# A change to a kernel

A Trainium2 kernel in raw Bass. Each change is traced through the code before it is run; then its result is given, and at the end why.

## The inputs

From the reference program:

~~~python
kernel_name = 'mk_cond_seq_d1_seqx_r4_e9ce3f'
~~~

The reference program's inputs, by name, type and shape:

~~~text
x: float32 [2, 1024, 288]
cond_1152: float32 [2, 288]
L0_cond_w_adaln: float32 [288, 1728]
L0_cond_b_adaln: float32 [1728]
L0_cond_w_qkv: float32 [288, 864]
L0_cond_b_qkv: float32 [864]
L0_cond_w_proj: float32 [288, 288]
L0_cond_b_proj: float32 [288]
L0_cond_w_gate: float32 [288, 4]
L0_cond_w1: float32 [4, 288, 1152]
L0_cond_b1: float32 [4, 1152]
L0_cond_w2: float32 [4, 1152, 288]
L0_cond_b2: float32 [4, 288]
~~~

## The kernel

This version passes the check below. Parts that the changes do not touch are left out, as marked.

~~~python
import math
from contextlib import ExitStack
import concourse.bass as bass
from concourse import mybir
ALU = mybir.AluOpType
ACT = mybir.ActivationFunctionType
AX = mybir.AxisListType
F32 = mybir.dt.float32
F32R = mybir.dt.float32r
F16 = mybir.dt.float16
I32 = mybir.dt.int32
U32 = mybir.dt.uint32
P = 128
B, N, C = 2, 1024, 288
T = B * N
NT = T // P
NH, HD = 16, 18
# ... lines 18 to 20 left out
NG = NH // GH
GG = B * NG
GC = GH * HD
HALF = N // 2
KT = N // P
# ... lines 26 to 53 left out
def split_weights(eng, hi, lo, raw, done):
# ... lines 55 to 58 left out
    for i, q in enumerate((1, 3)):
        s = slice(q * HP, q * HP + REM)
# ... lines 61 to 68 left out
def rounds(*stages, extra=None):
    for r in range(min(0, *(d for d, _ in stages)), NT + max(d for d, _ in stages)):
# ... lines 71 to 75 left out
def build_kernel(nc, x, cond, w_adaln, b_adaln, w_qkv, b_qkv, w_proj, b_proj, w_gate, w1, b1, w2, b2, out):
    outer = ExitStack()
    def sb(stack, name, shape, dt=F32):
        return stack.enter_context(nc.sbuf_tensor(name, shape, dt))
    def far(stack, name, shape, dt=F32):
        return stack.enter_context(nc.sbuf_tensor(name, shape, dt, side="right"))
    def pb(stack, name, shape, dt=F32):
        return stack.enter_context(nc.psum_tensor(name, shape, dt))
    def sem(stack, name):
        return stack.enter_context(nc.semaphore(name))
# ... lines 86 to 126 left out
class OutputTiles:
    BUFS = 4
    def __init__(self, sb, sem, stack, o_dram):
        self.o_dram = o_dram
        self.tiles = sb(stack, "o_in", [P, self.BUFS, 3 * P])
        self.stored = [sem(stack, f"out_st{i}") for i in range(2)]
        self.loaded = [sem(stack, f"o_ld{i}") for i in range(self.BUFS)]
    def load(self, sp, t):
        b, half, qt = t // KT, (t % KT) // QT, t % QT
# ... lines 136 to 143 left out
class LateWeights:
# ... lines 145 to 167 left out
    def projection_weights(self, far, stack, heads):
        words = far(stack, "wp", [P, B * 5 * C], F32R)
# ... lines 170 to 173 left out
        self.wg = far(stack, "wg", [P, 3, HP])
        self.bp_raw = far(stack, "bp_raw", [2 * HP, C])
        self.bp = far(stack, "bp", [2 * HP, B, C], F32R)
        self.ones = far(stack, "ones", [2 * HP, P], F32R)
# ... lines 178 to 203 left out
    def store_expert_biases(self, eng):
        eng.wait_ge(self.tail_ld, 48)
        eng.wait_ge(self.eb_ok, 2)
        for e in range(NE):
            s = slice(e * HT, (e + 1) * HT)
# ... lines 209 to 213 left out
    def load_tail_chunk(self, eng, i):
        c = slice(i * C, (i + 1) * C)
# ... lines 216 to 226 left out
    def store_tail_chunk(self, eng, i):
        c = slice(i * C, (i + 1) * C)
# ... lines 229 to 262 left out
    def load_piece(self, eng, e, i):
# ... lines 264 to 267 left out
        if i < 3:
            c = slice(i * self.PIECE, (i + 1) * self.PIECE)
# ... lines 270 to 274 left out
        else:
            r = slice((i - 3) * self.PIECE, (i - 2) * self.PIECE)
            eng.dma_start(buf[:, :, 0:C], self.w2[e, r].rearrange("(k p) n -> p k n", p=P))\
               .then_inc(self.piece_ld[i % 2], 16)
    def piece(self, e, i):
        (w1s, w2s), raw = self.places[e], self.raw(e, i)
        if i < 3:
            c = slice(i * self.PIECE, (i + 1) * self.PIECE)
            hi, lo = (w[:, :, c] for w in w1s)
        else:
            r = slice(3 * (i - 3), 3 * (i - 2))
# ... lines 286 to 290 left out
    def piece_high(self, act, e, i):
        raw, hi, _ = self.piece(e, i)
# ... lines 293 to 299 left out
    def split_piece(self, pool, e, i):
        raw, hi, _ = self.piece(e, i)
# ... lines 302 to 310 left out
def split_set(eng, wqk, raw, i, steps=range(4), done=0):
    wqk_hi, wqk_lo, _, w_ld, w_split, _ = wqk
# ... lines 313 to 315 left out
    for step in steps:
# ... lines 317 to 321 left out
        else:
            q = (1, 3)[step - 2]
            r = slice(q * HP, q * HP + REM)
# ... lines 325 to 327 left out
class HeadParts:
    Q_LO, Q_HI, K_HI, K_LO = range(4)
    BLOCK = 64
    MAX_ROW = 3 * HD
    STACKS = 3
    def __init__(self, nc, sb, sem, stack, x_hi, x_lo, wqk):
        self.nc, self.x, self.wqk = nc, (x_hi, x_lo), wqk
        self.parts = [sb(stack, f"parts{i}", [P, 4, 2, HALF], F32R) for i in range(2)]
        self.wqk_raw = f32(self.parts[1][:].rearrange("p a b n -> p (a b n)"))[:, 0:6 * C]\
            .rearrange("p (k a n) -> p k a n", k=3, a=2)
        self.stacks = [sb(stack, f"stack{i}", [P, 2, 2, 2, HALF], F32R) for i in range(2)]
        self.proj_f = sb(stack, "proj_f", [P, HALF])
        self.proj_mm = sem(stack, "proj_mm")
        self.proj_ok = sem(stack, "proj_ok")
        self.parts_ok = sem(stack, "parts_ok")
        self.ones_ok = sem(stack, "stack_ones_ok")
        self.stack_ld = [sem(stack, f"stack_ld{h}") for h in range(GH)]
# ... lines 345 to 354 left out
    def ones_rows(self, pool, i):
        for hh in range(2):
            s = slice(hh * self.BLOCK + HP, (hh + 1) * self.BLOCK)
            pool.memset(f32(self.stacks[i][s, :, 1]), 1.0).then_inc(self.ones_ok, 1)
            pool.wait_ge(self.ones_ok, 2 * i + hh + 1)
    def products(self, n, bank, some=slice(0, len(PRODUCTS))):
        _, half, at, width, _, _ = self.unit(n)
        nc, tok = self.nc, (n // len(BATCH_UNITS)) * N + half * HALF
        for i, (xs, xk, ws, wk) in list(enumerate(PRODUCTS))[some]:
            mm = nc.tensor.matmul(bank[0:width], self.wqk[ws][:, wk, at:at + width], self.x[xs][:, xk, tok:tok + HALF],
                                  start=(i == 0), stop=(i == 6))
        return mm
    def multiply(self, n, bank):
        self.products(n, bank[:]).then_inc(self.proj_mm, 1)
    def bias(self, n):
        kind, _, _, width, _, _ = self.unit(n)
        return self.wqk[2][0:width, kind:kind + 1]
    def high(self, act, n, bank):
        _, _, _, width, hi, _ = self.unit(n)
        act.wait_ge(self.proj_mm, n + 1)
        self.nc.scalar.activation(hi, bank[0:width], ACT.Identity, bias=self.bias(n))
    def whole(self, act, n, bank):
# ... lines 377 to 379 left out
        self.nc.scalar.activation(self.proj_f[0:width], bank[0:width], ACT.Identity, bias=self.bias(n))\
            .then_inc(self.proj_ok, 1)
    def low(self, pool, n):
        _, _, _, width, hi, lo = self.unit(n)
        pool.wait_ge(self.proj_ok, n + 1)
        pool.tensor_tensor(lo, self.proj_f[0:width], f32(hi), ALU.subtract).then_inc(self.parts_ok, 1)
    def load_stack(self, eng, g, some=range(GH)):
# ... lines 387 to 389 left out
        for h in some:
# ... lines 391 to 393 left out
            for q, (first, second) in enumerate(kinds):
                row = (h % 2) * self.BLOCK + q * HD
                dst = f32(self.stacks[g % self.STACKS][row:row + HD, h // 2])
                if head < 14:
                    r = slice(head % 7 * HD, head % 7 * HD + HD)
# ... lines 399 to 401 left out
                else:
                    for a, high in enumerate((first == self.Q_HI, second == self.K_HI)):
                        r = slice((2 * a + head - 14) * HD, (2 * a + head - 13) * HD)
# ... lines 405 to 407 left out
def setup(nc, sb, pb, sem, xt, cond, w_adaln, b_adaln, w_qkv, b_qkv, x_hi, x_lo, mod_late, g_mlp, ident, half_neg, v_aug,
# ... lines 409 to 412 left out
    with ctx:
# ... lines 414 to 466 left out
        def _(sp):
            for b in range(B):
                sp.dma_start(cond_t[:, :, b], cond[b].rearrange("(k p) -> p k", p=KC)).then_inc(cond_ld, 16)
            for part, cols in enumerate((slice(0, EARLY), slice(EARLY, MOD))):
# ... lines 471 to 485 left out
        def _(pool):
# ... lines 487 to 494 left out
            def roots(b):
                s = slice(b * KT, (b + 1) * KT)
# ... lines 497 to 499 left out
            def add_shift(t):
# ... lines 501 to 503 left out
                nc.gpsimd.tensor_tensor(h[:, t % 4, 0:C], x_in[:, t], mod_early[:, t // KT, SH_MSA:SH_MSA + C],
# ... lines 505 to 521 left out
        def _(act):
# ... lines 523 to 527 left out
            def normalise(t):
                act.wait_ge(shift_ok, 2 * (t // KT) + 2)
# ... lines 530 to 548 left out
        def _(dve):
# ... lines 550 to 567 left out
            def variances(b):
                s = slice(b * KT, (b + 1) * KT)
                dve.wait_ge(mv_ok, (b + 1) * KT)
                nc.vector.tensor_scalar(veps[:, s], mv[:, s, 1], LN_EPS, None, ALU.add).then_inc(veps_ok, 1)
            def shifts(b):
                s = slice(b * KT, (b + 1) * KT)
# ... lines 574 to 584 left out
            for t in range(KT):
                tile_stats(t)
            for t in range(KT):
# ... lines 588 to 594 left out
            def scale(t):
                dve.wait_ge(xn_ok, t + 1)
                nc.vector.tensor_tensor(x_in[:, t], x_in[:, t], mod_early[:, t // KT, SC_MSA:SC_MSA + C],
                                        ALU.mult).then_inc(xm_ok, 1)
            def low_parts(t):
                s = slice(t * P, (t + 1) * P)
# ... lines 601 to 608 left out
            def beside(r):
                if 2 * B + r < len(MOD_BLOCKS):
                    modulation(2 * B + r)
                for i in (2 * r, 2 * r + 1):
                    if i < KT:
                        tile_stats(KT + i)
                    if 0 <= i - 2 < KT:
                        tile_moments(KT + i - 2)
# ... lines 617 to 622 left out
        def _(pe):
            def modulation(i):
# ... lines 625 to 629 left out
                for k in range(KN):
                    rows = slice(0, KC + (k == KN - 1))
# ... lines 632 to 668 left out
            for _ in range(8):
                nc.tensor.matmul(mod_ps[0][0:7 * HD], wqk_hi[:, 0, 0:7 * HD], x_hi[:, 0, 0:HALF], start=True, stop=True)
STEPS = 2 * KT
# ... lines 672 to 678 left out
def score_item(g, st, h):
    before = sum(GH * STEPS + len(UNITS_IN.get(i, ())) for i in range(g))
    return LEAD_UNITS + before + GH * st + h + sum(st > at for at in UNITS_IN.get(g, ()))
def proj_item(n):
    if n < SETUP_UNITS + LEAD_UNITS:
        return n - SETUP_UNITS
    return next(score_item(g, st, GH - 1) + 1 for g in UNITS_IN for st in UNITS_IN[g] if UNITS_IN[g][st] == n)
class MaxPlan:
    def __init__(self):
        self.lead, self.steps, self.last = [], [[] for _ in range(STEPS * GG)], []
        self.rows_at, self.out_at, self.count, self.block = {}, {}, 0, 0
# ... lines 690 to 693 left out
        for t, items in enumerate(self.steps):
            g, st = t // STEPS, t % STEPS
# ... lines 696 to 699 left out
            if st == KT + 2:
                self.turn(items, "out", 2 * g)
            if st == 2 and g >= 1:
# ... lines 703 to 705 left out
        self.turn(self.last, "out", 2 * GG - 1)
        tail = next(t for t in reversed(range(len(self.steps))) if any(it[1] == "max" for it in self.steps[t])) + 1
        self.tail = score_item(tail // STEPS, tail % STEPS, 0)
        self.last_max = max(it[0] for items in self.steps for it in items if it[1] == "max")
    def maxima(self, items, upto):
        while self.block < min(upto, 2 * GG * BLOCKS):
# ... lines 712 to 714 left out
            items.append((self.count, "max", self.block // BLOCKS, self.block % BLOCKS, n))
            self.block, self.count = self.block + n, self.count + 1
    def turn(self, items, kind, turn):
        (self.rows_at if kind == "rows" else self.out_at)[turn] = self.count
        items.append((self.count, kind, turn, 0, 0))
        self.count += 1
def attention(nc, sb, pb, sem, w_qkv, ident, v_aug, wqk, heads, o_dram, late, outputs_in, mod_late):
    ctx = ExitStack()
    with ctx:
        w_split, parts_ok, stack_ld = wqk[4], heads.parts_ok, heads.stack_ld
        heads.stacks.append(sb(ctx, "stack2", [P, 2, 2, 2, HALF], F32R))
        stack = heads.stacks
# ... lines 727 to 736 left out
        m_ps = [pb(ctx, f"m_ps{i}", [P, 2, HALF]) for i in range(2)]
# ... lines 738 to 740 left out
        max_free = sem(ctx, "max_free")
        rowmax_ok = sem(ctx, "rowmax_ok")
        rows_step = sem(ctx, "rows_step")
        rows_ld = [[sem(ctx, f"rows_ld{i}_{j}") for j in range(PAIRS)] for i in range(2)]
# ... lines 745 to 750 left out
        plan = MaxPlan()
        def max_bank(n):
            return m_ps[n % 2][:, 0]
        def score_bank(k):
            spare = [m_ps[i][:, 1] for i in range(2)]
            first = [s_ps[(plan.tail + i) % S_BANKS][:] for i in range(S_BANKS)]
            return s_ps[k % S_BANKS][:] if k < plan.tail else (first + spare)[(k - plan.tail) % TAIL_BANKS]
        block = ctx.enter_context(nc.Block())
        @block.sync
        def _(sp):
# ... lines 761 to 764 left out
            def load_rows_of_max(g, half):
                sp.wait_ge(max_free, 2 + plan.rows_at[2 * g + half] + 1)
                for j in range(PAIRS):
                    for part, rows in enumerate((rows_hi, rows_lo)):
                        for hh in range(2):
                            row = hh * heads.BLOCK + heads.MAX_ROW + part
                            r = slice((hh * PAIRS + j) * QT, (hh * PAIRS + j + 1) * QT)
                            sp.dma_start(f32(stack[g % heads.STACKS][row:row + 1, j, 0, half])
# ... lines 773 to 775 left out
            def store(g, half):
                sp.wait_ge(max_free, 2 + plan.out_at[2 * g + half] + 1)
# ... lines 778 to 782 left out
            for g in range(GG):
# ... lines 784 to 794 left out
                if g == GG - 2:
                    for h in range(GH):
                        sp.wait_ge(stack_ld[h], heads.stack_count(GG - 1, h))
# ... lines 798 to 800 left out
                if g == GG - 1:
# ... lines 802 to 804 left out
                if g + 1 < GG:
                    load_rows_of_max(g + 1, 0)
                if g + 2 < GG:
                    load_stack(g + 2)
                if g == GG - 2:
                    for i in (2, 3):
                        late.load_piece(sp, 0, i)
            for half in range(2):
                sp.wait_ge(out_st[half], 16 * (GG - 1))
            for t in range(outputs_in.BUFS):
                outputs_in.load(sp, t)
            store(GG - 1, 1)
        @block.gpsimd
        def _(pool):
            def parts(n):
                _, _, _, width, hi, lo = heads.unit(n)
# ... lines 821 to 833 left out
            for g in range(GG - 2):
# ... lines 835 to 847 left out
        def _(act):
# ... lines 849 to 855 left out
            def exponential(g, st, h):
                k = score_item(g, st, h)
                act.wait_ge(slot_mm, k + 1)
                if h == 0:
                    act.wait_ge(pv_free, 16 * g + st + 1)
                nc.scalar.activation(probs[:, st % 2, h], score_bank(k), ACT.Exp, scale=SCALE)\
                  .then_inc(slot_free, 1)
            def out_of_bank(turn):
                act.wait_ge(pv_free, 2 + KT * (turn + 1))
                if turn >= 1:
                    act.wait_ge(max_mm, plan.out_at[turn - 1] + 1)
# ... lines 867 to 870 left out
            for g in range(GG):
                for st in range(STEPS):
                    for h in range(GH):
                        exponential(g, st, h)
                    if st == 0 and g >= 1:
                        out_of_bank(2 * g - 1)
                    if st == KT:
                        out_of_bank(2 * g)
                    if st in UNITS_IN.get(g, {}):
                        project(UNITS_IN[g][st])
            out_of_bank(2 * GG - 1)
        @block.vector
        def _(dve):
            nc.vector.memset(o_ps[:], 0.0).then_inc(zero_ok, 1)
            dve.sem_inc(max_free, 2)
            def maxima(n, turn, first, count):
                half = turn % 2
                dve.wait_ge(max_mm, n + 1)
                nc.vector.tensor_reduce(negmax[:, half, first:first + count], m_ps[n % 2][:], AX.X, ALU.max, negate=True)\
                  .then_inc(max_free, 1)
                if first + count == BLOCKS:
                    dve.wait_ge(max_free, 2 + n + 1)
# ... lines 893 to 895 left out
            def rows(n, turn):
                g, half = turn // 2, turn % 2
                bank = max_bank(n)
# ... lines 899 to 902 left out
                nc.vector.tensor_copy(rows_hi[:], bank[0:GH * QT, 0:P]).then_inc(rows_step, 1)
                dve.wait_ge(rows_step, turn + 1)
                nc.vector.tensor_tensor(rows_lo[:], bank[0:GH * QT, 0:P], f32(rows_hi[:]),
                                        ALU.subtract).then_inc(max_free, 1)
            def normalise(n, turn):
# ... lines 908 to 914 left out
                nc.vector.tensor_tensor(o_norm[:], o[:, :, 0:HD],
                                        rsum[:, half].unsqueeze(2).broadcast_to([P, QT * GH, HD]),
                                        ALU.mult).then_inc(max_free, 1)
            def item(n, kind, turn, first, count):
                if kind == "max":
                    maxima(n, turn, first, count)
                elif kind == "rows":
                    rows(n, turn)
                else:
                    normalise(n, turn)
            for items in (plan.lead, *plan.steps, plan.last):
                for it in items:
                    item(*it)
        @block.tensor
        def _(pe):
            pe.sem_inc(pv_free, 2)
            def project(n, some):
                k = proj_item(n)
                if some.start == 0:
                    pe.wait_ge(w_split, 12)
                    pe.wait_ge(slot_free, k + 1)
                mm = heads.products(n, s_ps[k % S_BANKS][:], some)
                if some.stop == len(PRODUCTS):
                    mm.then_inc(slot_mm, 1)
            def maxima(n, turn, first, count):
                g, half = turn // 2, turn % 2
                s = g % heads.STACKS
                pe.wait_ge(max_free, n + 1)
                for i in range(count):
                    if half == 0 and (first + i) % (BLOCKS // PAIRS) == 0:
                        for hh in range(2):
                            head = 2 * ((first + i) // (BLOCKS // PAIRS)) + hh
                            pe.wait_ge(stack_ld[head], heads.stack_count(g, head))
                    hh, kh, qt, j = ((first + i) % 2, (first + i) // 2 % 2, (first + i) // 4 % QT,
                                     (first + i) // (4 * QT))
                    r = slice(hh * heads.BLOCK, hh * heads.BLOCK + heads.MAX_ROW)
                    mm = nc.tensor.matmul(m_ps[n % 2][:, i], stack[s][r, j, 0, half, qt * P:(qt + 1) * P], stack[s][r, j, 1, kh],
                                          start=True, stop=True)
                mm.then_inc(max_mm, 1)
            def rows(n, turn):
                pe.wait_ge(max_free, n + 1)
                pe.wait_ge(rowmax_ok, turn + 1)
                nc.tensor.transpose(max_bank(n)[0:GH * QT, 0:P], rowmax[:, turn % 2], ident[:]).then_inc(max_mm, 1)
            def outputs(n, turn):
                pe.wait_ge(max_free, n + 1)
                pe.wait_ge(o_evac, turn + 1)
                for t in range(QT):
                    mm = nc.tensor.transpose(max_bank(n)[:, t * P:(t + 1) * P], o_sb[:, t * P:(t + 1) * P],
                                             ident[:])
                mm.then_inc(max_mm, 1)
            def item(n, kind, turn, first, count):
                if kind == "max":
                    maxima(n, turn, first, count)
                elif kind == "rows":
                    rows(n, turn)
                else:
                    outputs(n, turn)
            def scores(g, st, j):
                half, kt, s = st // KT, st % KT, g % heads.STACKS
                if kt == 0:
                    pe.wait_ge(rows_ld[half][j], 64 * (g + 1))
                for hh in range(2):
                    k = score_item(g, st, 2 * j + hh)
                    if k < plan.tail + S_BANKS:
                        pe.wait_ge(slot_free, k + 1)
                    else:
                        pe.wait_ge(slot_free, k + 1 - (TAIL_BANKS - S_BANKS))
                        pe.wait_ge(max_free, 2 + plan.last_max + 1)
                    r = slice(hh * heads.BLOCK, hh * heads.BLOCK + heads.MAX_ROW + 2)
                    nc.tensor.matmul(score_bank(k), stack[s][r, j, 1, kt // QT, (kt % QT) * P:(kt % QT + 1) * P],
                                     stack[s][r, j, 0, half], start=True, stop=True).then_inc(slot_mm, 1)
            def values(g, st):
                half, kt = st // KT, st % KT
                pe.wait_ge(slot_free, S_BANKS + score_item(g, st, GH - 1) + 1)
                if kt == 0:
                    n = 2 * g + half
                    if n == 0:
                        pe.wait_ge(zero_ok, 1)
                    else:
                        pe.wait_ge(o_evac, n)
                tile = (g // NG) * KT + kt
                for h in range(GH):
                    mm = nc.tensor.matmul(o_ps[h * HP:h * HP + HA], v_aug[:, tile, (g % NG) * GH + h],
                                          probs[:, st % 2, h], start=(kt == 0), stop=(kt == KT - 1))
                mm.then_inc(pv_free, 1)
            def busy(bank, count):
# ... lines 1001 to 1006 stand in the diff
                        r = slice(hh * heads.BLOCK, hh * heads.BLOCK + heads.MAX_ROW)
                        nc.tensor.matmul(s_ps[hh][:], stack[0][r, 0, 0, 0, 0:P], stack[0][r, 0, 1, 0], start=True, stop=True)
            busy(0, 8)
            for i, it in enumerate(plan.lead):
                item(*it)
                if i >= 4 + 2 * LEAD_UNITS:
                    if i == 4 + 2 * LEAD_UNITS:
                        pe.wait_ge(slot_free, S_BANKS + 2)
                    busy(1, 2)
                if 3 <= i < 3 + 2 * LEAD_UNITS:
                    unit, second = divmod(i - 3, 2)
                    project(SETUP_UNITS + unit, slice(4, len(PRODUCTS)) if second else slice(0, 4))
            for g in range(GG):
                for st in range(STEPS):
                    items = plan.steps[STEPS * g + st]
                    tail = score_item(g, st, 0) >= plan.tail
                    scores(g, st, 0)
                    if tail:
                        scores(g, st, 1)
                    for it in items[:1]:
                        item(*it)
                    if st >= 1:
# ... lines 1029 to 1035 stand in the diff
                    unit = UNITS_IN.get(g, {}).get(st)
                    if unit is not None:
                        project(unit, slice(0, 4))
                    for it in items[2:]:
                        item(*it)
                    if unit is not None:
                        project(unit, slice(4, len(PRODUCTS)))
            values(GG - 1, STEPS - 1)
            busy_at_end(3)
            for it in plan.last:
                item(*it)
            busy_at_end(6)
def between(nc, sb, pb, sem, xt, ot, outputs_in, mod_late, ident, half_neg, xn_dram, gate_bank, logits, late, x1_st):
    ctx = ExitStack()
    DEEP = X1_BUFS
    QUAD = P // HP
    PIECES_FROM = 11
    with ctx:
        o_in = outputs_in.tiles
        sb(ctx, "place1", [P, EXPERT_WORDS], F32R)
        late.w_raw = sb(ctx, "w_raw1", [P, 2, 3, late.PIECE])
        x_t = sb(ctx, "x2_t", [P, 2, QUAD, 3, P])
        gate_t = sb(ctx, "gate_t", [P, 2, P])
        x_in = sb(ctx, "xr", [P, DEEP, C])
        ot_hi = sb(ctx, "ot_hi", [P, 3, 3, P], F32R)
        ot_lo = sb(ctx, "ot_lo", [P, 3, 2, P], F32R)
        x1 = sb(ctx, "x1", [P, DEEP, C])
        stats = sb(ctx, "stats2", [P, 2, 6])
        mv = sb(ctx, "mv2", [P, 4, 2])
        veps = sb(ctx, "veps2", [P, NT])
        rstd = sb(ctx, "rstd2", [P, NT])
        xc = sb(ctx, "xc", [P, 3, C])
        xs = sb(ctx, "xs", [P, 3, C])
        h = sb(ctx, "h2", [P, 4, 3 * P])
        to_ps = [pb(ctx, f"to_ps{i}", [P, 3, P]) for i in range(3)]
        y_ps = [pb(ctx, f"y_ps{i}", [P, 512]) for i in range(2)]
        tx_ps = [pb(ctx, f"tx_ps{i}", [P, 3, P]) for i in range(2)]
        quad_ps, back_ps = gate_bank[:, 0:P], gate_bank[:, P:2 * P]
        xr_ld = [sem(ctx, f"xr_ld{i}") for i in range(DEEP)]
        xn_st = [sem(ctx, f"xn_st{i}") for i in range(4)]
        h_one = sem(ctx, "h_one")
        orem_ok = sem(ctx, "orem_ok")
        to_mm = sem(ctx, "to_mm")
        ohi_ok = sem(ctx, "ohi_ok")
        olo_ok = sem(ctx, "olo_ok")
        y_mm = sem(ctx, "y_mm")
        x1_ok = sem(ctx, "x1_ok")
        stat_ok = sem(ctx, "stat_ok2")
        mv_ok = sem(ctx, "mv_ok2")
        veps_ok = sem(ctx, "veps_ok2")
        rstd_ok = sem(ctx, "rstd_ok2")
        xc_ok = sem(ctx, "xc_ok")
        xs_ok = sem(ctx, "xs_ok")
        h_ok = sem(ctx, "h_ok2")
        rem_ok = sem(ctx, "rem_ok2")
        tx_mm = sem(ctx, "tx_mm")
        xt_ok = sem(ctx, "xt_ok2")
        quad_mm = sem(ctx, "quad_mm")
        quad_ok = sem(ctx, "quad_ok")
        block = ctx.enter_context(nc.Block())
        @block.sync
        def _(sp):
            def load(t):
                if t >= 4:
                    sp.wait_ge(to_mm, t - 3)
                    if t == KT:
                        for half in range(2):
                            sp.wait_ge(outputs_in.stored[half], 16 * GG)
                    outputs_in.load(sp, t)
            def load_x(t):
                if t >= DEEP:
                    sp.wait_ge(x1_ok, t - DEEP + 1)
                sp.dma_start(x_in[:, t % DEEP], xt[:, t]).then_inc(xr_ld[t % DEEP], 16)
            def store(t):
                sp.wait_ge(x1_ok, t + 1)
                sp.dma_start(ot[:, t], x1[:, t % DEEP]).then_inc(x1_st[t % DEEP], 16)
            def store_row(t):
                sp.wait_ge(rem_ok, t + 1)
                sp.dma_start(xn_dram[:, t], h[:, t % 4]).then_inc(xn_st[t % 4], 16)
            def piece(r):
# ... lines 1116 to 1124 left out
        def _(pool):
# ... lines 1126 to 1131 left out
            def add_shift(t):
# ... lines 1133 to 1136 left out
                nc.gpsimd.tensor_tensor(h[:, t % 4, 0:C], xs[:, t % 3], mod_late[:, t // KT, SH_MLP:SH_MLP + C],
# ... lines 1138 to 1144 left out
        def _(act):
# ... lines 1146 to 1179 left out
        def _(dve):
# ... lines 1181 to 1199 left out
            def variance_and_centre(t):
# ... lines 1201 to 1205 left out
                nc.vector.scalar_tensor_tensor(out=xc[:, t % 3], in0=x1[:, t % DEEP], scalar=mv[:, t % 4, 0:1],
                                               in1=mod_late[:, t // KT, SC_MLP:SC_MLP + C],
# ... lines 1208 to 1221 left out
        def _(pe):
# ... lines 1223 to 1229 left out
            def project(t):
# ... lines 1231 to 1236 left out
                nc.tensor.matmul(y_ps[t % 2][:, 0:C], late.ones[:], late.bp[:, t // KT], start=True, stop=False)
                for i, (xs, xk, ws, wk) in enumerate(PRODUCTS):
                    mm = nc.tensor.matmul(y_ps[t % 2][:, 0:C], (ot_hi, ot_lo)[xs][:, t % 3, xk],
                                          (late.wp_hi, late.wp_lo)[ws][t // KT][:, wk],
# ... lines 1241 to 1271 left out
def mixture(nc, sb, pb, sem, out, xn_dram, g_mlp, ident, gate_bank, logits, late, weights, add_st):
# ... lines 1273 to 1280 left out
    with ctx:
# ... lines 1282 to 1295 left out
        with routing:
# ... lines 1297 to 1316 left out
            count = routing_buffer("r_count", [NE])
# ... lines 1318 to 1344 left out
            hot_b = routing_buffer("r_hot_b", [2, KT, P], F16)
# ... lines 1346 to 1402 left out
        def _(sp):
# ... lines 1404 to 1410 left out
        def _(pool):
# ... lines 1412 to 1476 left out
        def _(act):
# ... lines 1478 to 1515 left out
        def _(dve):
# ... lines 1517 to 1520 left out
            for i in range(NE):
                for js, beat in ((slice(0, i), ALU.is_gt), (slice(i + 1, NE), ALU.is_ge)):
# ... lines 1523 to 1537 left out
            nc.vector.tensor_reduce(count[:], chosen[:], AX.X, ALU.add).then_inc(count_ok, 1)
# ... lines 1539 to 1614 left out
            by_row = [P, KT, P]
            for i in range(2 * NE):
                if i >= 2:
                    dve.wait_ge(table_mm, i - 1)
                rows = row_of[:, i // 2, (i % 2) * KT:(i % 2 + 1) * KT]
# ... lines 1620 to 1638 left out
            nc.vector.tensor_scalar(ids_b[:], idx[:], KT, None, ALU.bitwise_and).then_inc(ids_ok, 1)
# ... lines 1640 to 1648 left out
            def x_low(j):
                rem = slice(2 * HP, BIAS_AT)
# ... lines 1651 to 1654 left out
            def hidden_low(j):
                for c in range(UP):
                    s = slice(3 * c, 3 * (c + 1))
# ... lines 1658 to 1688 left out
        def _(pe):
# ... lines 1690 to 1692 left out
            nc.tensor.matmul(counts[:, 0:NE], before[:], count[:], start=True, stop=True)
            nc.tensor.matmul(counts[:, NE:2 * NE], ones[:], count[:], start=True, stop=True).then_inc(count_mm, 1)
            for i in range(2 * NE):
                pe.wait_ge(hot_ok, i + 2)
                for j in range(KT):
                    k, t = i // 2, (i % 2) * KT + j
# ... lines 1699 to 1778 left out
~~~

## The check

Each version is built for the chip and then run in the instruction-level simulator with its race detector on. The run must end, and the outputs must be finite and agree with the reference within bounds. A version can fail by a data race, a semaphore race, a deadlock, NaN or inf, wrong values, a read of memory that it has not written, or a refusal by the build. The simulator fills memory that was never written with NaN and refuses most reads of bytes that still belong to an earlier tile. The race detector takes semaphore waits and drains, with what follows from them, as order. Queue order serves between TensorE's matmuls and transposes, except in the row-tile case below; on another engine it does not order a compute instruction's write after an earlier compute instruction's read, whatever the distance. It also counts as data races, when nothing orders them, two engines on one PSUM bank and 32-partition quadrant, reads included; two matmuls from different row tiles of one tiling mode into one bank and quadrant; and two Pool instructions in which different Q7 cores both read or both write the same 16 partitions, the cores being counted from each operand's start partition. A wait on an engine's compute instruction covers its earlier compute instructions. Most reads of SBUF or PSUM bytes last written under another tensor's name are refused, padding included.

## Change 1, to the kernel above

~~~diff
--- before.py
+++ after.py
@@ -1001,6 +1001,11 @@
                 for _ in range(count):
                     nc.tensor.matmul(s_ps[bank][0:7 * HD], wqk[0][:, 0, 0:7 * HD], heads.x[0][:, 0, 0:HALF], start=True,
                                      stop=True)
+            def busy_in_tail(count):
+                bank = m_ps[plan.out_at[2 * GG - 1] % 2][:, 0]
+                for _ in range(count):
+                    r = slice(0, heads.MAX_ROW)
+                    nc.tensor.matmul(bank, stack[0][r, 0, 0, 0, 0:P], stack[0][r, 0, 1, 0], start=True, stop=True)
             def busy_at_end(count):
                 for _ in range(count):
                     for hh in range(2):
@@ -1029,7 +1034,9 @@
                         values(g, st - 1)
                     elif g >= 1:
                         values(g - 1, STEPS - 1)
-                    if not tail:
+                    if tail:
+                        busy_in_tail(2)
+                    else:
                         scores(g, st, 1)
                     for it in items[1:2]:
                         item(*it)
~~~

### Trace

1. Inventory. Hunk one adds `busy_in_tail(count)`: TensorE matmuls with `start=True, stop=True` into `m_ps[plan.out_at[2 * GG - 1] % 2][:, 0]`, reading `stack[0][0:54, 0, 0, 0, 0:P]` and `stack[0][0:54, 0, 1, 0]`. Hunk two calls `busy_in_tail(2)` on each step with `tail` true, after `values`, and leaves `scores(g, st, 1)` in the `else`. No wait and no increment is added.

2. Does the branch lose scores? When `tail` is true, `scores(g, st, 1)` already ran before `items[:1]`; otherwise the `else` runs it. Each pair is still issued once, so `slot_mm` counts stay.

3. Operands. K is 54 from partition 0, M is 128, N is HALF = 512 fp32, which is one 2 KiB bank. The stationary and moving slices are F32R in SBUF. `busy_at_end` reads the same slices of `stack[0]` for hh = 0. With GG = 8 and three stacks, group 6 is the last user of `stack[0]`, and its stack was waited for before its maxima. The reads hold written data.

4. Does the target meet the spare score banks? Those are `m_ps[i][:, 1]`; the target is `[:, 0]`. `m_ps[i]` is [P, 2, 512] fp32, so index 1 is another bank. No overlap there.

5. Row tiles: a `max` item of two blocks from an even start gives `[:, 0]` hh = 0, rows 0:54, the same tile as the new matmul. Transposes contract over 128 partitions, another tiling mode. That closes the row-tile question for such items.

6. Which items use the target? Let L = `plan.out_at[15]`. Bank parity is n % 2, so L, L-2, L-4 share the target. L is made by `self.turn(self.last, "out", 2 * GG - 1)`. Out turn 14 is made at `st == KT + 2` = 10 of group 7. Half 1 scores at st = 8 wait `rows_ld[half][j]`, whose DMA follows the rows item of turn 15, which itself needs every maximum. So the maxima and rows 15 are done before step 8, and out 14 is L-1. Item L-2 is therefore rows 15, or out 13 (st = 2) if that comes later. Neither is a `max` item.

7. Is the last maximum safe? The first tail step issues k = tail .. tail+3 before the busy pair. The bank budget suggests S_BANKS = 3 (8 less four for `m_ps` and one for `o_ps`; the defining line is left out). Then k = tail+3 runs `pe.wait_ge(max_free, 2 + plan.last_max + 1)`. VectorE's read of the last maximum, and of all earlier items, is ordered.

8. Is item L-2 safe? Take rows 15. TensorE transposes into `max_bank(n)[0:16, 0:P]`; VectorE then runs `tensor_copy(rows_hi[:], bank[...])` and the subtract, and only the subtract raises `max_free`, to 2 + (L-2) + 1 = L+1. TensorE waits: score waits reach only last_max+3, below L+1; item L-1 waits `max_free >= L`, which covers L-3; item L waits L+1, but it is in `plan.last`, after all tail busy calls. `slot_free` comes from ACT, whose exponentials wait on nothing from that rows read.

9. Does another chain cover it? `rows_ld` at st = 8 does, since the DMA follows `max_free` for that rows item. It helps only busy calls from step 8 on. The tail starts one step after the last maximum. With rows 15 at, say, st = 5, the busy pair of st 5 or 6 writes the bank with no wait after the transpose. An escape exists only if rows 15 stands in step 7 behind the busy call; the placing lines (696 to 699) are left out. That would leave no steps for the rows DMA to land. If out 13 is L-2 instead, VectorE's `normalise` reads that bank and nothing before st = 8 covers it.

10. The consequence: TensorE writes bank `[:, 0]` over all quadrants while VectorE may read partitions 0:16 of it. The Trainium skill's page on PSUM says two engines on one bank and quadrant at once collide, and must be guarded by semaphore per bank and quadrant. Queue order holds among TensorE instructions but says nothing of VectorE's read.

11. Weighing: branch, operands, spare banks and the last maximum hold. The fault expected first is the unguarded write over the rows (or out 13) bank during VectorE's read; wrong row maxima would be its value-side effect. The remaining doubt is the unseen placement of rows 15. Forecast: a data race on PSUM.

Verdict before the run: it fails with a data race (chance of passing: 21 in 100).

### Result

The version failed with a data race.

~~~text
PsumBankConflict: PSUM bank conflict (core 0): DVE READ(m_ps1) and the earlier PE WRITE(m_ps1) both use PSUM bank 5, partitions 0-31, and nothing orders them: the earlier instruction is PE instruction #1900 and engine DVE is only synchronized with PE instructions through #1894.
Prior Instruction I-6139 :  PE Matmult out=[dt.float32@m_ps1_set:[[1024, 128], [1, 512]]] in=[dt.float32r@stack0_set+1024:[[4096, 54], [1, 512]], dt.float32r@stack0_set:[[4096, 54], [1, 128]]] start_tensor_calc=True stop_tensor_calc=True tile_size=(64, 128) tile_position=(0, 0) 
Current Instruction I-3440 : DVE TensorCopy wait:S[rows_ld0_1]>=512 out=[dt.float32r@rows_hi_set:[[128, 16], [1, 128]]] in=[dt.float32@m_ps1_set:[[1024, 16], [1, 128]]]  update:S[rows_step]++1
~~~

## Trying a fix

Steps 8 and 9 found it: `rows_ld0_1` at 512 places the TensorCopy in rows 15, whose reading of `m_ps1` races PE #1900 from `busy_in_tail`, beyond #1894. The filler needs an idle bank and that bank's VectorE release; a rows 15 wait alone would stall it.

~~~diff
--- before.py
+++ after.py
@@ -1002,6 +1002,8 @@
                     nc.tensor.matmul(s_ps[bank][0:7 * HD], wqk[0][:, 0, 0:7 * HD], heads.x[0][:, 0, 0:HALF], start=True,
                                      stop=True)
-            def busy_in_tail(count):
-                bank = m_ps[plan.out_at[2 * GG - 1] % 2][:, 0]
+            def busy_in_tail(count, st):
+                n = plan.out_at[2 * GG - 1] - (st < KT + 2)
+                bank = max_bank(n)
+                pe.wait_ge(max_free, n + 1)
                 for _ in range(count):
                     r = slice(0, heads.MAX_ROW)
@@ -1036,5 +1038,5 @@
                         values(g - 1, STEPS - 1)
                     if tail:
-                        busy_in_tail(2)
+                        busy_in_tail(2, st)
                     else:
                         scores(g, st, 1)
~~~

Before step 10 the filler takes the bank of L-1 and waits for VectorE's release of L-3; from step 10 it takes L's bank after the release of L-2, rows 15. Each wait equals the one that the coming item makes. The risk is a deadlock if L-3 is issued after the first tail call. The matching parity of rows 15 and L puts rows 15 at L-2, so L-3 is likely the last maximum or out 13, already issued. Chance of passing: 87 in 100.

The patched version passed the check.

The run confirms that the patched filler orders its bank writes after VectorE's reads, and ends; the patched version was not run on a chip. This is a cure: both matmuls of each tail call stay, and before step 10 the filler changes banks, giving up its one fixed target. The bank choice and the wait were not tested apart. That 512 means rows 15 rests on a left-out wait, so it is likely, as is the place of L-3.

## Why change 1 failed

The rule, from the check and the Trainium skill's PSUM page: accesses by two engines to one bank and quadrant need a semaphore between them. In the passing kernel each item waited `max_free >= n + 1`, which covers item n-2, the last one in its bank; the filler was a writer outside that scheme. A chip is harmed: the matmul can overwrite the transposed maxima, or collide with the read.

The trace in hindsight. The forecast was right, and by the real cause. Steps 6, 8 and 9 decided it: bank parity likely puts rows 15 on the target bank, and no wait of TensorE before st = 8 covers its read. Step 7's S_BANKS = 3 was inferred from the bank budget, and step 9 rested on the left-out placing of rows 15. The result settles that doubt: a filler matmul wrote the bank before the copy read it, with nothing to order them. With the copy read as rows 15, it also settles step 6's alternative: only out 13 could stand between rows 15 and L-1, and then rows 15 would be L-3 with the other parity, so rows 15 is L-2. The patched waits cover item n-2 of the chosen bank whichever of the two it is; the numbering bears only on whether L-3 is issued before the first tail call. The steps at which rows 15 and the tail fall remain unprinted.

To carry over. When filler matmuls are added into a double-buffered PSUM bank, find by parity every item that still uses that bank, and check that TensorE waits for the last access of any other engine to it, here VectorE's read, not just for the last item of one kind.
